# A change to a kernel

A Trainium2 kernel in raw Bass. Each change is traced through the code before it is run; then its result is given, and at the end why.

## The inputs

From the reference program:

~~~python
kernel_name = 'mk_prb_d1_jaxref_r4_306c30'
_drawn_inputs = setup_inputs
def setup_inputs(seed: int=0):
    np.random.seed(seed)
    _w = jnp.asarray
    def _L0_attn_setup():
        import jax, jax.numpy as jnp
        import numpy as np
        import math
        NH, NKV, D = (32, 8, 128)
        def _alibi_slopes(n):
            cp2 = 2 ** math.floor(math.log2(n))
            base = 2.0 ** (-8.0 / cp2)
            slopes = base ** np.arange(1, cp2 + 1, dtype=np.float32)
            if cp2 != n:
                extra_base = 2.0 ** (-4.0 / cp2)
                extra = extra_base ** np.arange(1, 1 + 2 * (n - cp2), 2, dtype=np.float32)
                slopes = np.concatenate([slopes, extra])
            return slopes.astype(np.float32)
        key = jax.random.key(seed)
        k1, k2, k3 = jax.random.split(key, 3)
        B, S, H = (4, 256, 1024)
        qkv_out = NH * D + 2 * NKV * D
        return {'hidden_states': jax.random.normal(k1, (B, S, H), jnp.float32) * 0.02, 'w_qkv': jax.random.normal(k2, (H, qkv_out), jnp.float32) * 0.02, 'w_o': jax.random.normal(k3, (NH * D, H), jnp.float32) * 0.02}
    _L0_attn_in = _L0_attn_setup()
    def _L0_ffn_setup():
        import jax, jax.numpy as jnp
        import numpy as np
        RANKS = (8, 16, 32, 64)
        TOPK = 1
        SCALING = 1.0 / 4
        key = jax.random.key(seed)
        ks = jax.random.split(key, 7)
        D_IN, D_OUT, MAX_R, N_RANKS = (1024, 1024, 64, len(RANKS))
        B_, S_ = (4, 512)
        return {'hidden_states': jax.random.normal(ks[0], (B_, S_, D_IN), jnp.float32), 'W': jax.random.normal(ks[1], (D_OUT, D_IN), jnp.float32) * 0.02, 'b': jax.random.normal(ks[2], (D_OUT,), jnp.float32) * 0.02, 'A': jax.random.normal(ks[3], (MAX_R, D_IN), jnp.float32) * 0.02, 'B': jnp.zeros((D_OUT, MAX_R), jnp.float32) + jax.random.normal(ks[4], (D_OUT, MAX_R), jnp.float32) * 0.02, 'gate_w': jax.random.normal(ks[5], (N_RANKS, D_IN), jnp.float32) * 0.02, 'gate_b': jax.random.normal(ks[6], (N_RANKS,), jnp.float32) * 0.02}
    _L0_ffn_in = _L0_ffn_setup()
    _d = {'L0_attn_hidden_states': _L0_attn_in['hidden_states'], 'L0_attn_w_qkv': _L0_attn_in['w_qkv'], 'L0_attn_w_o': _L0_attn_in['w_o'], 'L0_ffn_W': _L0_ffn_in['W'], 'L0_ffn_b': _L0_ffn_in['b'], 'L0_ffn_A': _L0_ffn_in['A'], 'L0_ffn_B': _L0_ffn_in['B'], 'L0_ffn_gate_w': _L0_ffn_in['gate_w'], 'L0_ffn_gate_b': _L0_ffn_in['gate_b']}
    _x0 = _d['L0_attn_hidden_states']
    _d['L0_attn_hidden_states'] = jax.random.normal(jax.random.fold_in(jax.random.key(seed), 1), (4, 512, 1024), dtype=_x0.dtype)
    del _x0
    return _d
def setup_inputs(seed=0):
    import zlib
    import numpy as np
    out = dict(_drawn_inputs(seed))
    spreads = {}
    factors = {'L0_ffn_b': 3.562, 'L0_ffn_gate_b': 25.518}
    for name, (base, spread) in spreads.items():
        noise = np.random.default_rng([zlib.crc32(name.encode()), seed]).standard_normal(out[name].shape)
        drawn = base * np.exp(spread * noise) if base else spread * noise
        out[name] = jnp.asarray(drawn.astype(out[name].dtype))
    for name, factor in factors.items():
        out[name] = (out[name] * factor).astype(out[name].dtype)
    return out
~~~

## The kernel

This version passes the check below. Parts that the changes do not touch are left out, as marked.

~~~python
from contextlib import ExitStack
import numpy as np
import concourse.bass as bass
from concourse import mybir
ALU = mybir.AluOpType
ACT = mybir.ActivationFunctionType
AX = mybir.AxisListType
F32 = mybir.dt.float32
F32R = mybir.dt.float32r
P = 128
HIDDEN = 1024
HEADS = 32
KV_HEADS = 8
G = HEADS // KV_HEADS
D = 128
BATCH = 4
SEQ = 512
# ... lines 18 to 26 left out
PAIRS = BATCH // 2
TT = 8
KT = 4
QT = SEQ // P
NP = QT * (QT + 1) // 2 * P
OFF = [P * (i * (i + 1) // 2) for i in range(QT)]
TOFF = {0: 0, 1: 512, 3: 896, 2: 1024}
MATRICES = 7
VALUES, KEYS, FFN, Q0, Q1, Q2, Q3 = range(MATRICES)
QUERIES = {Q0: 0, Q1: 1, Q2: 2, Q3: 3}
STEPS = 7
STARTS = (0, 1, 3)
LAST = Q3
TOTAL = PAIRS * MATRICES * STEPS
UNITS = BATCH * HEADS
EARLY = 6
SETS = UNITS // G
PARTS = 2 * STEPS
SHARES = (range(0, 4), range(4, 7), range(7, 11), range(11, 14))
OUT_SUMS = ((0, 3), (0, 2), (0, 6), (0, 4), (1, 3), (1, 2), (1, 6), (1, 4))
# ... lines 47 to 61 stand in the diff
        base = 16512
        def at(name, offset, shape, dt=F32):
            return nc.alloc_sbuf_tensor_at(name, shape, dt, offset=base + offset)
        def sem(name):
            return ctx.enter_context(nc.semaphore(name))
        K = 1024
        x_hi = at("x_hi", 0, [P, STEPS, KT, SEQ], F32R)
        x_lo = at("x_lo", 56 * K, [P, STEPS, KT, SEQ], F32R)
        x_raw = at("x_raw", 56 * K, [P, STEPS, KT, SEQ])
        w_hi = at("w_hi", 112 * K, [P, 3, 1024], F32R)
        w_lo = at("w_lo", 124 * K, [P, 3, 1024], F32R)
        raw = [at(f"raw{i}", (136 + 8 * i) * K, [P, KT * 512]) for i in range(4)]
        res_a = at("res_a", 168 * K, [P, 4, 512])
        res_b = at("res_b", 176 * K, [P, 4, 512])
        res_hi = at("res_hi", 184 * K, [P, 4, 512], F32R)
        lora_hi = at("lora_hi", 184 * K, [P, HIDDEN], F32R)
        lora_lo = at("lora_lo", 188 * K, [P, HIDDEN], F32R)
        lora_raw = at("lora_raw", 176 * K, [P, HIDDEN])
        rows = at("rows", 16 * K, [P, TT, HIDDEN])
        ag_raw = at("ag_raw", 192 * K, [P, 8 * AG])
        ag_hi = at("ag_hi", 192 * K + 2176, [P, 8 * AG], F32R)
        ag_lo = at("ag_lo", 192 * K + 4352, [P, 8 * AG], F32R)
        ag_rows = at("ag_rows", 192 * K + 6528, [P, 1024])
        ag_out = at("ag_out", 192 * K + 10624, [P, TT, AG])
        u_mask = at("u_mask", 192 * K, [P, TT, R])
        u_hi = at("u_hi", 192 * K + 2176, [P, 1024], F32R)
# ... lines 88 to 93 stand in the diff
        moments = at("moments", rest + 640, [P, TT, 2])
        rstd = at("rstd", rest + 704, [P, TT])
        root = at("root", rest + 736, [P, TT])
# ... lines 97 to 104 left out
        row_inv = at("row_inv", rest + 1632, [P, QT])
        d_mask = at("d_mask", rest + 1664, [P, QT, R])
# ... lines 107 to 121 stand in the diff
        op_raw = [at(f"op_raw{i}", place_, [P, 2, P]) for i, place_ in enumerate(places)]
        op_raw[6] = at("op_last", rest + 1664, [P, 2, P])
        acc = at("acc", 180 * K, [P, ACC_PLACES, 2, HIDDEN])
        qk_s = nc.dram_tensor("qk_s", (BATCH, HEADS + KV_HEADS, P, 2, SEQ), F32).ap()
# ... lines 126 to 131 stand in the diff
        score_bank = {3: ps_c[:, :], 2: ps_b[:, 0:3 * P], 0: ps_a[:, 0:P], 1: ps_a[:, 2 * P:4 * P]}
        score_rest = ps_a[:, P:2 * P]
# ... lines 134 to 160 left out
        s_bank = sem("s_bank")
# ... lines 162 to 187 left out
        s_u_hi = sem("s_u_hi")
        s_u_lo = sem("s_u_lo")
# ... lines 190 to 199 stand in the diff
        s_neg_max = sem("s_neg_max")
        s_exp = sem("s_exp")
# ... lines 202 to 211 left out
        s_fill = sem("s_fill")
# ... lines 213 to 215 left out
        def number(pr, m, st):
            return (pr * MATRICES + m) * STEPS + st
# ... lines 218 to 250 left out
        def unit(n):
            return n // (2 * G) % PAIRS, n // GROUP_UNITS, n // G % 2, n % G
        def fills(n):
            s, c = (n - 2) // G - 1, (n - 2) % G
            if s < 0 or s >= SETS:
                return []
            return [(s, part // STEPS, part % STEPS) for part in SHARES[c]]
        def shaped(n):
            s, c = (n - 1) // G - 1, (n - 1) % G
            if not 0 <= s < SETS:
                return s, [], []
            return s, [OUT_SUMS[i] for i in SUM_SHARES[c]], list(SHARES[c])
        def at_blocks(s, tile):
            one, two = at_raw[s % 2]
            first, second = slice(tile * P, (tile + 1) * P), slice((tile + 2) * P, (tile + 3) * P)
            return one[:, :, first], two[:, :, first], one[:, :, second], two[:, :, second]
        def op_source(s, part):
            tile, k = part // STEPS, part % STEPS
            b11, b21, _, b22 = at_blocks(s, tile)
# ... lines 270 to 295 stand in the diff
            sp.dma_start(ident[:, :], consts[:, SEQ:SEQ + P]).then_inc(s_ident, 16)
            def tokens(pr, t):
                if pr:
                    sp.wait_ge(s_bank, 4 * (number(pr - 1, LAST, t + 2) + 1))
                for j in range(2):
                    sp.dma_start(rows[:, 2 * t + j, :],
                                 x[bass.ds((pr * 2 + j) * SEQ + t * P, P), :]).then_inc(s_rows[2 * t + j], 16)
            def weights(pr, m, i, st):
# ... lines 304 to 309 stand in the diff
            tokens(0, 2)
            tokens(0, 3)
            for i in range(1, 4):
                weights(0, 0, i, None)
            for pr in range(PAIRS):
# ... lines 315 to 360 stand in the diff
                (pr, _, b, _), tile = unit(p // 2 * G), p % 2
                if p >= ACC_PLACES:
# ... lines 363 to 366 left out
            def put_out(p):
                (pr, g, b, _), tile = unit(p // 2 * G), p % 2
                sp.wait_ge(s_acc, STEPS * (p + 1))
                for half in range(2):
                    to = out if g == GROUPS - 1 else acc_s
# ... lines 372 to 385 left out
            sp.wait_ge(s_bank, 4 * (number(PAIRS - 1, LAST, 2) + 1))
            for n in range(UNITS):
# ... lines 388 to 397 left out
                sp.dma_start(q[:, n % 2].bitcast(F32), qk_s[pr * 2 + b, g * G + h]).then_inc(s_q[n % 2], 16)
                if h == 0:
                    if n >= 2 * G:
                        sp.wait_ge(s_o, (n - G) // 2)
                    sp.dma_start(v[:, s % 2].bitcast(F32),
                                 v_s[pr * 2 + b, g].rearrange("p l t d -> p l (t d)")).then_inc(s_v[s % 2], 16)
                if n == 0:
                    sp.wait_ge(s_bank, 4 * (number(PAIRS - 1, LAST, 4) + 1))
                    sp.dma_start(dist[:, :], consts[:, 0:SEQ]).then_inc(s_dist, 16)
# ... lines 407 to 410 left out
            for i in range(ACC_PLACES):
                sp.wait_ge(s_out[i], 32 * len(range(i, 2 * SETS, ACC_PLACES)))
        @block.gpsimd
        def _(pool):
            pool.dma_start(gbias[:, :], gate_b.partition_broadcast(P)).then_inc(s_const, 16)
            pool.dma_start(slopes[:, :], consts[:, SEQ + P:SEQ + P + HEADS]).then_inc(s_const, 16)
            pool.dma_start(lora_raw[0:LK, :], w_lora).then_inc(s_lora_raw, 16)
            def differences(pr, t):
                i, mine = pr * QT + t, slice(t * P, (t + 1) * P)
# ... lines 420 to 423 left out
                nc.gpsimd.tensor_tensor(t3, b22, t3, ALU.subtract).then_inc(s_t, 1)
                nc.gpsimd.tensor_tensor(t2, b22, t1, ALU.subtract).then_inc(s_t, 1)
                if pr and t == 0:
                    pool.wait_ge(s_bank, 4 * number(pr, VALUES, 0))
                pool.wait_ge(s_x_raw, 3 * i + 3)
                pool.wait_ge(s_t, 3 * i + 2)
                nc.gpsimd.tensor_tensor(t4, b21, t2, ALU.subtract).then_inc(s_t, 1)
            differences(0, 0)
            def store(m, pr, i, j, level, source, signal):
# ... lines 433 to 438 left out
                first = (HEADS if m == KEYS else 8 * QUERIES[m]) + 4 * i
# ... lines 440 to 444 left out
            for pr in range(PAIRS):
                for m in range(MATRICES):
# ... lines 447 to 455 left out
                    if m == FFN:
# ... lines 457 to 465 left out
                        pool.wait_ge(s_drain_v, drained(number(pr, m, 1), 3)[1])
# ... lines 467 to 469 left out
                        pool.wait_ge(s_drain_v, drained(number(pr, m, 4), 3)[1])
                        pool.dma_start(block_of(acc_s, pr, 1, 1), res_a[:, :, :]).then_inc(s_store_a, 16)
                        pool.wait_ge(s_drain_v, drained(number(pr, m, 5), 3)[1])
# ... lines 473 to 475 left out
                        pool.wait_ge(s_drain_v, drained(number(pr, m, 6), 3)[1])
# ... lines 477 to 486 left out
                    pool.wait_ge(s_drain_v, drained(number(pr, m, 6), 3)[1])
                    store(m, pr, 1, 0, 1, res_b[:, :, :], s_store_b)
                    if m == LAST and pr + 1 < PAIRS:
                        differences(pr + 1, 0)
            def out_sum(s, tile, k):
                b11, b21, b12, b22 = at_blocks(s, tile)
                to = op_raw[k][:, :, :]
                first, second = {3: (b12, b11), 2: (b22, op_raw[3][:, :, :]), 4: (b22, b12),
                                 6: (b21, op_raw[2][:, :, :])}[k]
                if k == 6 and (s or tile):
                    pool.wait_ge(s_op_lo, op_used(s, tile * STEPS + k))
                elif s or tile:
                    pool.wait_ge(s_fill, op_used(s, tile * STEPS + k))
                if k in (2, 6):
                    pool.wait_ge(s_op_sum, len(OUT_SUMS) * s + OUT_SUMS.index((tile, {2: 3, 6: 2}[k])) + 1)
                nc.gpsimd.tensor_tensor(to, first, second, ALU.subtract).then_inc(s_op_sum, 1)
            def out_low(s, part):
                if s or part >= STEPS:
                    pool.wait_ge(s_fill, op_used(s, part))
# ... lines 506 to 531 stand in the diff
                    if s == 0:
                        pool.wait_ge(s_bias, G)
                    pool.wait_ge(s_at_raw, G // 2 * (s + 1))
                for tile, k in new_sums:
# ... lines 536 to 543 stand in the diff
                (st_hi, st_lo), (mv_hi, mv_lo) = st, mv
                pe.matmul(to, st_hi, mv_hi, start=start, stop=False, skip_group_check=True)
                pe.matmul(to, st_hi, mv_lo, start=False, stop=False, skip_group_check=True)
                return pe.matmul(to, st_lo, mv_hi, start=False, stop=stop, skip_group_check=True)
            def operand(n, kt, s):
                _, m, st = place(n)
                slot, at_ = (2 * n + kt // 2) % 3, 512 * (kt % 2)
                if m in (VALUES, FFN):
                    mine, whole = slice(s * P, (s + 1) * P), slice(at_, at_ + 512)
                    return ((x_hi[:, st, kt, mine], x_lo[:, st, kt, mine]),
                            (w_hi[:, slot, whole], w_lo[:, slot, whole]))
                mine = slice(at_ + s * P, at_ + (s + 1) * P)
                return ((w_hi[:, slot, mine], w_lo[:, slot, mine]),
                        (x_hi[:, st, kt, :], x_lo[:, st, kt, :]))
# ... lines 558 to 562 left out
            def lora(to, s, half, operands):
                mine, cols = slice(s * P, (s + 1) * P), slice(half * 512, (half + 1) * 512)
# ... lines 565 to 569 left out
            def step(pr, m, st):
# ... lines 571 to 575 left out
                for kt in range(KT):
                    if kt % 2 == 0:
                        weights_ready(n, kt // 2)
                        if m == VALUES and st >= 2:
                            pe.wait_ge(s_x_lo, 10 * pr + 2 * (st - 2) + kt // 2 + 1)
                    if kt == 2:
                        between(pr, m, st)
                    for s in range(4):
# ... lines 584 to 596 left out
                        if kt == KT - 1:
                            last.then_inc(s_bank, 1)
            def turn(pr, t):
                for c, bank in enumerate(turned(pr, t)):
# ... lines 601 to 603 left out
                    if t == 0 and pr:
                        pe.wait_ge(*drained(number(pr, VALUES, 0) - 2, c))
                    if t == 1 and pr:
                        pe.wait_ge(*drained(number(pr, VALUES, 0) - 1, c))
# ... lines 608 to 615 left out
            def first_tile(pr, t):
# ... lines 617 to 627 left out
                last.then_inc(s_bank, 1)
# ... lines 629 to 686 left out
            def scores(n):
# ... lines 688 to 691 left out
                for c, i in enumerate((3, 2, 0, 1)):
# ... lines 693 to 696 left out
                    cut, keys = slice(i * P, (i + 1) * P), slice(0, (i + 1) * P)
# ... lines 698 to 721 left out
            def attend(n):
                s, first = n // G, n - 1
                if first % G == 0:
                    pe.wait_ge(s_v[s % 2], 16 * (s // 2 + 1))
                pe.wait_ge(s_pt_lo, 3 * n + 3)
                if first >= 2:
                    pe.wait_ge(s_at_raw, first // 2)
                for half, js in enumerate(((0, 1), (0, 1, 3, 2))):
                    for j in js:
                        tile = slice(j * P, (j + 1) * P)
                        since, until = max(2 * half, j), 2 * half + 2
                        cols = slice(TOFF[j] + (since - j) * P, TOFF[j] + (until - j) * P)
                        to = o_banks[half][:, :].rearrange("p (u c) -> p u c", u=2)[:, :, (since - 2 * half) * P:2 * P]
                        last = product(to, (v[:, s % 2, 0, tile], v[:, s % 2, 1, tile]),
                                       (pt_hi[:, :, cols], pt_lo[:, :, cols]), j == 0, j == js[-1])
                last.then_inc(s_o, 1)
            def fill_in(s, tile, k):
# ... lines 739 to 752 stand in the diff
            for pr in range(PAIRS):
                first_step(pr)
                for m in range(MATRICES):
                    for st in range(1 if m == VALUES else 0, STEPS):
                        after_between(pr, m, st)
                        step(pr, m, st)
            for n in range(UNITS + G + 2):
# ... lines 760 to 764 left out
                if n == 1:
                    pe.wait_ge(*drained(TOTAL - 2, 3))
                    for s in range(4):
                        pe.wait_ge(*drained(TOTAL - 1, s))
# ... lines 769 to 777 left out
        def _(act):
            def high(to, source, signal):
                nc.scalar.activation(to, source, ACT.Copy).then_inc(signal, 1)
            def weights(n, half):
# ... lines 782 to 785 left out
                if before >= 0:
                    if before % 2:
                        act.wait_ge(s_bank, 4 * (before // 2 + 1))
# ... lines 789 to 806 left out
            def turned_tile(pr, t):
                i, mine = pr * QT + t, slice(t * P, (t + 1) * P)
# ... lines 809 to 814 left out
            def second_tile(pr, t):
                i, mine = pr * QT + t, slice(t * P, (t + 1) * P)
# ... lines 817 to 831 left out
            def leave(n):
# ... lines 833 to 835 left out
                if st in (0, 2, 3):
# ... lines 837 to 841 left out
                    for s in range(4):
                        act.wait_ge(s_bank, 4 * n + s + 1)
                        high(res[:, s, :], bank_of(n, s)[:, :], s_drain_a)
                    return
                i = {1: 0, 4: 1, 5: 2, 6: 3}[st]
                if st == 6:
                    act.wait_ge(s_store_h, stores_h(pr, m, 3))
                    act.wait_ge(s_res_lo, 3 * plain(pr, m) + 3)
                    for s in range(4):
                        act.wait_ge(s_bank, 4 * n + s + 1)
# ... lines 852 to 901 left out
            def outputs(n):
                s = n // G
                act.wait_ge(s_o, (n + 1) // 2)
                if s >= 2:
                    act.wait_ge(s_op_lo, PARTS * (s - 1))
# ... lines 907 to 909 left out
                for half, bank in enumerate(o_banks):
                    last = nc.scalar.activation(at_raw[s % 2][n % G // 2][:, :, half * 2 * P:(half + 1) * 2 * P],
# ... lines 912 to 919 left out
            def out_high(s, part):
                k = part % STEPS
                if s or part >= STEPS:
                    act.wait_ge(s_fill, op_used(s, part))
                if k in (0, 1, 5):
                    act.wait_ge(s_at_raw, G // 2 * (s + 1))
# ... lines 926 to 939 stand in the diff
            turned_tile(0, 0)
            normalised(0, 1)
# ... lines 942 to 945 left out
            for pr in range(PAIRS):
                operands(pr)
                for m in range(MATRICES):
                    for st in range(STEPS):
                        n = number(pr, m, st)
                        weights(n + 1, 0)
                        later_operand(pr, m, st, 0)
                        if m or st:
# ... lines 954 to 962 stand in the diff
                if 3 <= n < UNITS + 2 and n % 2:
                    outputs(n - 2)
# ... lines 965 to 970 left out
                        exponential(n, c)
                for part in new:
# ... lines 973 to 980 stand in the diff
            def link(ins):
                links[0] += 1
                ins.then_inc(s_link, 1)
                dve.wait_ge(s_link, links[0])
            def low(to, source, high, signal):
                nc.vector.tensor_tensor(to, source, high.bitcast(F32), ALU.subtract).then_inc(signal, 1)
            def weights(n, half):
                if n >= TOTAL:
                    return
                dve.wait_ge(s_w_hi, split(n, half))
                low(w_lo[:, (2 * n + half) % 3, :], raw[WEIGHT[place(n)[2]]][:, half * 1024:(half + 1) * 1024],
                    w_hi[:, (2 * n + half) % 3, :], s_w_lo)
            def deviation(pr, t):
# ... lines 994 to 1003 left out
                nc.vector.tensor_scalar(root[:, two], moments[:, two, 1], EPS, None, ALU.add).then_inc(s_var, 1)
# ... lines 1005 to 1015 left out
            def turned_tile(pr, t):
                i, mine = pr * QT + t, slice(t * P, (t + 1) * P)
                b11 = in_tiles(turned(pr, t)[0])
                dve.wait_ge(s_x_raw, 3 * i + 1)
                nc.vector.tensor_tensor(x_raw[:, 3, :, mine], x_raw[:, 4, :, mine], b11, ALU.subtract).then_inc(s_t1, 1)
                dve.wait_ge(s_x0_hi, i + 1)
                low(x_lo[:, 0, :, mine], b11, x_hi[:, 0, :, mine], s_x0_lo)
            def second_tile(pr, t):
                i, mine = pr * QT + t, slice(t * P, (t + 1) * P)
# ... lines 1025 to 1035 left out
            def later_operand(pr, m, st, half):
# ... lines 1037 to 1039 left out
                part = slice(2 * half, 2 * half + 2)
                low(x_lo[:, st + 1, part, :], x_raw[:, st + 1, part, :], x_hi[:, st + 1, part, :], s_x_lo)
            def weight_sums(pr, m, st):
                a11, a12, a21, a22 = (r[:, :] for r in raw)
                g = pr * MATRICES + m
                if st == 0:
                    dve.wait_ge(s_raw[2], 16 * (g + 1))
                    dve.wait_ge(s_raw[3], 16 * (2 * g + 1))
                    nc.vector.tensor_tensor(a22, a21, a22, ALU.add).then_inc(s_sum, 1)
                    dve.wait_ge(s_sum, sums(pr, m) + 1)
                    nc.vector.tensor_tensor(a21, a11, a21, ALU.subtract).then_inc(s_sum, 1)
                    dve.wait_ge(s_w_lo, split(number(pr, m, 0), 1))
                    dve.wait_ge(s_sum, sums(pr, m) + 2)
                    nc.vector.tensor_tensor(a11, a22, a11, ALU.subtract).then_inc(s_sum, 1)
                if st == 1:
                    dve.wait_ge(s_w_lo, split(number(pr, m, 1), 1))
                    dve.wait_ge(s_sum, sums(pr, m) + 3)
                    nc.vector.tensor_tensor(a12, a12, a11, ALU.subtract).then_inc(s_sum, 1)
            def add(res, n, s):
                dve.wait_ge(s_bank, 4 * n + s + 1)
                nc.vector.tensor_tensor(res[:, s, :], bank_of(n, s)[:, :], res[:, s, :], ALU.add).then_inc(s_drain_v, 1)
            def leave(n):
# ... lines 1062 to 1078 left out
                if st == 6:
                    dve.wait_ge(s_store_b, stores_r(pr, m, 1))
                    for s in range(4):
                        dve.wait_ge(s_last_hi, 4 * plain(pr, m) + s + 1)
                        low(res_b[:, s, :], bank_of(n, s)[:, :], res_hi[:, s, :], s_drain_v)
# ... lines 1084 to 1146 left out
            def gate_scores():
# ... lines 1148 to 1151 left out
                nc.vector.tensor_tensor(d, z, gate_col[:, 0].unsqueeze(2).to_broadcast([P, TT, E]),
                                        ALU.subtract).then_inc(s_gate, 1)
# ... lines 1154 to 1164 left out
            def gate_masks():
# ... lines 1166 to 1179 left out
                nc.vector.tensor_tensor(d_mask[:, :, :], u_mask[:, 0:QT, :], u_mask[:, QT:TT, :],
                                        ALU.subtract).then_inc(s_u, 1)
            def bias_of(h):
                nc.vector.tensor_scalar(bias[:, h, :], dist[:, :], slopes[:, h:h + 1], None, ALU.mult).then_inc(s_bias, 1)
            def next_bias(g, h):
                dve.wait_ge(s_bias, (g - 1) * G + h + 1)
                nc.vector.tensor_scalar(bias[:, h, :], bias[:, h, :], slopes[:, g * G + h:g * G + h + 1], None,
                                        ALU.mult).then_inc(s_bias, 1)
            def maxima(n):
                pr, g, b, h = unit(n)
                dve.wait_ge(s_bias, g * G + h + 1)
                if n >= 2:
                    dve.wait_ge(s_pt, 3 * (n - 1))
                for c, i in enumerate(SCORES):
# ... lines 1194 to 1196 left out
                    if i == 1:
                        first = probs[:, n % 2, 0:P]
                        nc.vector.tensor_tensor(first, score_rest, bias[:, h, SEQ - P:SEQ], ALU.add).then_inc(s_rest, 1)
# ... lines 1200 to 1202 left out
                    nc.vector.tensor_tensor_reduce(
                        out=to, in0=score_bank[i], in1=added, scale=-SCALE, scalar=3e38,
                        op0=ALU.add, op1=ALU.min, accum_out=neg_max[:, i:i + 1]).then_inc(s_neg_max, 1)
# ... lines 1206 to 1219 left out
            def transposed(n):
                for i, (ps, to, width) in enumerate(t_banks):
                    dve.wait_ge(s_pt_hi, 3 * n + i + 1)
                    low(pt_lo[:, n % 2, to:to + width], ps[:, 0:width], pt_hi[:, n % 2, to:to + width], s_pt_lo)
            def add_fill(s, tile, k):
                p = 2 * s + tile
                f = STEPS * p + k
                half, second = {0: (0, 0), 1: (0, 0), 2: (0, 1), 3: (1, 1), 4: (1, 1), 5: (0, 1), 6: (1, 0)}[k]
                dve.wait_ge(s_acc_in[p % ACC_PLACES], 32 * (p // ACC_PLACES + 1))
                dve.wait_ge(s_fill, f + 1)
                before = f - {1: 1, 4: 1, 5: 3}.get(k, 7)
                if before >= 0:
# ... lines 1232 to 1243 stand in the diff
            reciprocals(0, 1)
            turned_tile(0, 0)
# ... lines 1246 to 1249 left out
            for pr in range(PAIRS):
                operands(pr)
                for m in range(MATRICES):
                    for st in range(STEPS):
                        n = number(pr, m, st)
# ... lines 1255 to 1259 left out
                            weight_sums(pr, m, st)
                        if m or st:
# ... lines 1262 to 1272 stand in the diff
                if 1 <= n < UNITS:
                    maxima(n)
                for f in todo[:1]:
# ... lines 1276 to 1289 stand in the diff
    dist = np.where(rel >= 0, np.sqrt(np.maximum(rel, 0).astype(np.float32)), np.float32(MASKED))
    slopes = np.float32(2.0 ** (-8.0 / HEADS)) ** np.arange(1, HEADS + 1, dtype=np.float32)
    ratios = slopes.astype(np.float64)
    ratios[G:] = ratios[G:] / ratios[:-G]
    ratios[:G] /= -SCALE
# ... lines 1295 to 1298 left out
def kernel(L0_attn_hidden_states, L0_attn_w_qkv, L0_attn_w_o, L0_ffn_W, L0_ffn_b, L0_ffn_A, L0_ffn_B,
# ... lines 1300 to 1305 left out
    matrices = {VALUES: w_qkv[:, 5], KEYS: w_qkv[:, 4], FFN: np.asarray(L0_ffn_W).T,
                Q0: w_qkv[:, 0], Q1: w_qkv[:, 1], Q2: w_qkv[:, 2], Q3: w_qkv[:, 3]}
# ... lines 1308 to 1323 left out
~~~

## The check

Each version is built for the chip and then run in the instruction-level simulator with its race detector on. The run must end, and the outputs must be finite and agree with the reference within bounds. A version can fail by a data race, a semaphore race, a deadlock, NaN or inf, wrong values, a read of memory that it has not written, or a refusal by the build. The simulator fills memory that was never written with NaN and refuses most reads of bytes that still belong to an earlier tile.

## Change 1, to the kernel above

~~~diff
--- before.py
+++ after.py
@@ -47,15 +47,13 @@
 SUM_SHARES = (range(0, 3), range(3, 4), range(4, 7), range(7, 8))
 GROUPS = KV_HEADS
 GROUP_UNITS = SETS // GROUPS * G
-WO_SUMS = (4, 2, 5, 3)
-WO_SUMS_IN = {6: (4, 2), 7: (5,), 8: (3,)}
-WO_HIGHS = (1, 2, 0, 6, 3, 4, 5)
-HIGHS_IN = {6: (1,), 7: (2,), 8: (0, 6), 9: (3, 4), 10: (5,)}
-WO_LOWS = (1, 0, 6, 2, 3, 4, 5)
-LOWS_EARLY = {9: (2,), 10: (4,)}
-LOWS_LAST = {6: (1,), 8: (0, 6), 9: (3,), 10: (5,)}
-WO_PLACES = 9
-WO_TURNS = (2, 1, 3, 0, 4, 6, 5)
+QUARTERS = 4 * KV_HEADS
+JOBS = QUARTERS * STEPS
+WO_ORDER = (6, 1, 0, 4, 2, 5, 3)
+STEP_JOBS = (0, 5, 4, 7, 7, 4, 3)
+LAST_JOBS = (1, 5, 4, 7, 4, 2, 0)
+SLOTS = 4
+WO_PLACES = 11
 ACC_PLACES = 3
 def block_program(nc, x, w_all, w_o, w_ag, w_lora, gate_b, consts, out):
     with ExitStack() as ctx:
@@ -88,6 +86,8 @@
         u_lo = at("u_lo", 192 * K + 6528, [P, 1024], F32R)
         d_hi = at("d_hi", 192 * K, [P, 512], F32R)
         d_lo = at("d_lo", 192 * K + 10624, [P, 512], F32R)
+        wp_raw = [at(f"wp_raw{i}", (192 + i) * K, [P, 256]) for i in range(4)]
+        wp = at("wp", 196 * K, [P, SLOTS, 2, 256], F32R)
         rest = 192 * K + 12800
         ident = at("ident", rest, [P, P])
         stats = at("stats", rest + 512, [P, 2, 2, 6])
@@ -107,15 +107,13 @@
         q = at("q", 0, [P, 2, 2, SEQ], F32R)
         k = at("k", 8 * K, [P, 2, 2, SEQ], F32R)
         v = at("v", 16 * K, [P, 2, 2, SEQ], F32R)
-        wo_raw = [at(f"wo_raw{i}", (24, 28, 42, 46)[i] * K, [P, 1024]) for i in range(4)]
         at_raw = [[at(f"at_raw{i}{j}", ((50, 165), (169, 173))[i][j] * K, [P, 2, SEQ]) for j in range(2)] for i in range(2)]
         dist = at("dist", 32 * K, [P, SEQ])
-        bias = at("bias", 34 * K, [P, G, SEQ])
+        bias = at("bias", 24 * K, [P, G, SEQ])
         probs = at("probs", 56 * K, [P, 2, NP])
         pt_hi = at("pt_hi", 66 * K, [P, 2, NP], F32R)
         pt_lo = at("pt_lo", 76 * K, [P, 2, NP], F32R)
-        wo = at("wo", 86 * K, [P, WO_PLACES, 2, 1024], F32R)
-        wo_sum = at("wo_sum", 86 * K, [P, WO_PLACES, 2, 1024])
+        wo = [at(f"wo{i}", place_ * K, [P, 2, 1024], F32R) for i, place_ in enumerate((*range(86, 158, 8), 34, 42))]
         op_hi = at("op_hi", 158 * K, [P, STEPS, 2, P], F32R)
         places = [i * K for i in (177, 178, 179, 54, 55, 32, 33)]
         op_lo = [at(f"op_lo{i}", place_, [P, 2, P], F32R) for i, place_ in enumerate(places)]
@@ -126,6 +124,7 @@
         v_s = nc.dram_tensor("v_s", (BATCH, KV_HEADS, P, 2, QT, D), F32).ap()
         acc_s = nc.dram_tensor("acc_s", (TOKENS, HIDDEN), F32).ap()
         lora_s = nc.dram_tensor("lora_s", (2, LK, HIDDEN), F32).ap()
+        wo_s = nc.dram_tensor("wo_s", (KV_HEADS, STEPS, P, 2, 1024), F32).ap()
         banks = [ctx.enter_context(nc.psum_tensor(f"ps{i}", [P, 512], F32)) for i in range(8)]
         ps_c, ps_b, ps_a, ps_t0, ps_t1, ps_o = banks[0:6]
         fill = banks[6:8]
@@ -190,10 +189,12 @@
         s_q = [sem(f"s_q{i}") for i in range(2)]
         s_k = [sem(f"s_k{i}") for i in range(2)]
         s_v = [sem(f"s_v{i}") for i in range(2)]
-        s_wo_raw = [sem(f"s_wo_raw{i}") for i in range(4)]
-        s_wo_sum = sem("s_wo_sum")
-        s_wo_hi = sem("s_wo_hi")
-        s_wo_lo = sem("s_wo_lo")
+        s_wp_raw = [sem(f"s_wp_raw{i}") for i in range(4)]
+        s_wp_sum = sem("s_wp_sum")
+        s_wp_hi = sem("s_wp_hi")
+        s_wp_lo = sem("s_wp_lo")
+        s_wp_out = [sem(f"s_wp_out{i}") for i in range(SLOTS)]
+        s_wo = [sem(f"s_wo{i}") for i in range(STEPS)]
         s_bias = sem("s_bias")
         s_scores = sem("s_scores")
         s_rest = sem("s_rest")
@@ -270,26 +271,28 @@
             return {0: b11, 1: b21, 5: b22}.get(k, op_raw[k][:, :, :])
         def op_used(s, part):
             return PARTS * s + part - STEPS + 1
-        def making(n, table):
-            group, place_ = (n + G) // GROUP_UNITS, (n + G) % GROUP_UNITS
-            return [(group, i) for i in table.get(place_, ())] if group < GROUPS else []
-        def summed(group, step):
-            return len(WO_SUMS) * group + WO_SUMS.index(step) + 1
-        def made(group, step):
-            return STEPS * group + WO_HIGHS.index(step) + 1
-        def low_made(group, step):
-            return STEPS * group + WO_LOWS.index(step) + 1
+        def jobs(pr, m, st, part=None):
+            if m not in QUERIES:
+                return []
+            first, count = 0, 0
+            for m_ in range(Q0, m + 1):
+                for st_ in range(STEPS if m_ < m else st + 1):
+                    first += count
+                    count = (LAST_JOBS if m_ == LAST else STEP_JOBS)[st_]
+            per_pair = JOBS // PAIRS
+            mine = [pr * per_pair + j for j in range(first, min(first + count, per_pair))]
+            half = (len(mine) + 1) // 2
+            return mine if part is None else mine[:half] if part == 0 else mine[half:]
+        def wp_source(step):
+            return wp_raw[{0: 0, 1: 1, 6: 3, 4: 2, 2: 3, 5: 1, 3: 0}[step]][:, :]
         def wo_place(group, step):
-            return (STEPS * group + WO_TURNS.index(step)) % WO_PLACES
+            return (STEPS * group + step) % WO_PLACES
         def used(group, step):
-            turn_ = STEPS * group + WO_TURNS.index(step) - WO_PLACES
+            turn_ = STEPS * group + step - WO_PLACES
             if turn_ < 0:
-                return s_bank, 4 * TOTAL
+                return None
             last = SETS // GROUPS * (turn_ // STEPS + 1) - 1
-            return s_fill, PARTS * last + STEPS + WO_TURNS[turn_ % STEPS] + 1
-        def wo_source(group, step):
-            return {0: wo_raw[0][:, :], 1: wo_raw[1][:, :], 6: wo_raw[3][:, :], 4: wo_raw[2][:, :],
-                    5: wo_raw[1][:, :]}.get(step, wo_sum[:, wo_place(group, step), 1])
+            return PARTS * last + STEPS + turn_ % STEPS + 1
         block = ctx.enter_context(nc.Block())
         @block.sync
         def _(sp):
@@ -304,6 +307,28 @@
                 if st is not None:
                     sp.wait_ge(s_w_lo, split(number(pr, m, 0) + st, 1))
                 sp.dma_start(raw[i][:, :], w_all[m, i]).then_inc(s_raw[i], 16)
+            def quarter(c, i):
+                group, part = c // 4, c % 4
+                head = group * G + 2 * (i % 2) + part // 2
+                first = (i // 2) * 512 + (part % 2) * 256
+                sp.dma_start(wp_raw[i][:, :], w_o[bass.ds(head * P, P), first:first + 256]).then_inc(s_wp_raw[i], 16)
+            def operands_out(pr, m, st):
+                if m == Q0 and st == 0:
+                    sp.wait_ge(s_bank, 4 * (number(pr, FFN, STEPS - 1) + 1))
+                    for i in range(4):
+                        quarter(pr * QUARTERS // PAIRS, i)
+                for j in jobs(pr, m, st):
+                    c, i = j // STEPS, j % STEPS
+                    part = slice(c % 4 * 256, (c % 4 + 1) * 256)
+                    sp.wait_ge(s_wp_lo, j + 1)
+                    sp.dma_start(wo_s[c // 4, WO_ORDER[i], :, :, part], wp[:, j % SLOTS].bitcast(F32)
+                                 ).then_inc(s_wp_out[j % SLOTS], 16)
+                    if i >= 3 and (c + 1) % (QUARTERS // PAIRS):
+                        sp.wait_ge(s_wp_sum, 4 * (c + 1))
+                        quarter(c + 1, {3: 2, 4: 3, 5: 1, 6: 0}[i])
+            def operands_are_out(count):
+                for i in range(SLOTS):
+                    sp.wait_ge(s_wp_out[i], 16 * len(range(i, count, SLOTS)))
             tokens(0, 0)
             tokens(0, 1)
             weights(0, 0, 0, None)
@@ -315,46 +340,56 @@
                 for m in range(MATRICES):
                     if m == VALUES:
                         sp.wait_ge(s_xt, 2 * TT * (pr + 1))
+                        operands_are_out(JOBS // PAIRS * pr)
                         sp.dma_start(ag_raw[:, :], w_ag).then_inc(s_ag_raw, 16)
                     follow = None if pr == PAIRS - 1 and m == MATRICES - 1 else (m + 1) % MATRICES
+                    operands_out(pr, m, 0)
                     if follow is not None:
                         sp.wait_ge(s_sum, sums(pr, m) + 4)
                         sp.wait_ge(s_w_lo, split(number(pr, m, 2), 1))
                         sp.dma_start(raw[0][:, :], w_all[follow, 0]).then_inc(s_raw[0], 16)
+                    operands_out(pr, m, 1)
                     sp.wait_ge(s_w_lo, split(number(pr, m, 3), 1))
                     sp.dma_start(raw[3][:, :], w_all[m, 3]).then_inc(s_raw[3], 16)
                     if m == LAST and follow is not None:
                         tokens(pr + 1, 0)
+                    operands_out(pr, m, 2)
                     if follow is not None:
                         sp.wait_ge(s_w_lo, split(number(pr, m, 4), 1))
                         sp.dma_start(raw[2][:, :], w_all[follow, 2]).then_inc(s_raw[2], 16)
                         if m == LAST:
                             tokens(pr + 1, 1)
+                    operands_out(pr, m, 3)
+                    if follow is not None:
                         sp.wait_ge(s_w_lo, split(number(pr, m, 5), 1))
                         sp.dma_start(raw[1][:, :], w_all[follow, 1]).then_inc(s_raw[1], 16)
                         if m == LAST:
                             tokens(pr + 1, 2)
+                    operands_out(pr, m, 4)
+                    if follow is not None:
                         sp.wait_ge(s_w_lo, split(number(pr, m, 6), 1))
                         sp.dma_start(raw[3][:, :], w_all[follow, 3]).then_inc(s_raw[3], 16)
                         if m == LAST:
                             tokens(pr + 1, 3)
-            def out_block(group, i):
-                half, pair = i // 2, i % 2
-                head = group * G + 2 * pair
-                sp.dma_start(wo_raw[i][:, :].rearrange("p (h c) -> p h c", h=2),
-                             w_o[bass.ds(head * P, 2 * P), half * 512:(half + 1) * 512].rearrange("(h p) c -> p h c", p=P)
-                             ).then_inc(s_wo_raw[i], 16)
+                    operands_out(pr, m, 5)
+                    operands_out(pr, m, 6)
+            def out_operand(group, step):
+                if used(group, step) is not None:
+                    sp.wait_ge(s_fill, used(group, step))
+                sp.dma_start(wo[wo_place(group, step)][:, :, :].bitcast(F32), wo_s[group, step]).then_inc(s_wo[step], 16)
             def out_weights(n):
                 if n in (1, 2):
-                    sp.wait_ge(s_bank, 4 * TOTAL)
-                    for i in ((0, 2), (1, 3))[n - 1]:
-                        out_block(0, i)
-                group = n // GROUP_UNITS
-                if n % GROUP_UNITS == 2 * G + 2 and group + 1 < GROUPS:
-                    sp.wait_ge(s_wo_lo, STEPS * (group + 1))
-                    sp.wait_ge(s_wo_sum, len(WO_SUMS) * (group + 1))
-                    for i in range(4):
-                        out_block(group + 1, i)
+                    if n == 1:
+                        sp.wait_ge(s_bank, 4 * TOTAL)
+                        operands_are_out(JOBS)
+                    for step in (range(0, 4), range(4, STEPS))[n - 1]:
+                        out_operand(0, step)
+                group, since = n // GROUP_UNITS, n % GROUP_UNITS
+                if since == 6 and group:
+                    for step in range(4, STEPS):
+                        out_operand(group, step)
+                if since in range(10, 14) and group + 1 < GROUPS:
+                    out_operand(group + 1, since - 10)
             def sums_home(pr, b, t):
                 return bass.ds((pr * TT + b * QT + t) * P, P)
             def take_in(p):
@@ -506,26 +541,6 @@
                 pool.wait_ge(s_op_hi, PARTS * s + part + 1)
                 nc.gpsimd.tensor_tensor(op_lo[part % STEPS][:, :, :], op_source(s, part),
                                         op_hi[:, part % STEPS].bitcast(F32), ALU.subtract).then_inc(s_op_lo, 1)
-            def wo_sums(group, step):
-                a11, a12, a21, a22 = (r[:, :] for r in wo_raw)
-                s2, s1 = (wo_source(group, i) for i in (2, 3))
-                to, first, second, op = {4: (a21, a11, a21, ALU.subtract), 2: (s2, a22, a21, ALU.subtract),
-                                         5: (a12, a12, s2, ALU.subtract), 3: (s1, s2, a11, ALU.add)}[step]
-                if step == 4:
-                    pool.wait_ge(s_wo_raw[0], 16 * (group + 1))
-                    pool.wait_ge(s_wo_raw[2], 16 * (group + 1))
-                if step == 2:
-                    pool.wait_ge(s_wo_raw[3], 16 * (group + 1))
-                if step in (2, 3):
-                    pool.wait_ge(*used(group, step))
-                if step != 4:
-                    pool.wait_ge(s_wo_sum, summed(group, 4 if step == 2 else 2))
-                if step == 5:
-                    pool.wait_ge(s_wo_lo, low_made(group, 1))
-                for i in range(4):
-                    cut = slice(i * 256, (i + 1) * 256)
-                    last = nc.gpsimd.tensor_tensor(to[:, cut], first[:, cut], second[:, cut], op)
-                last.then_inc(s_wo_sum, 1)
             for n in range(UNITS + G + 2):
                 s, new_sums, new = shaped(n)
                 if new_sums:
@@ -536,8 +551,6 @@
                     out_sum(s, tile, k)
                 for part in new:
                     out_low(s, part)
-                for group, step in making(n, WO_SUMS_IN):
-                    wo_sums(group, step)
         @block.tensor
         def _(pe):
             def product(to, st, mv, start, stop):
@@ -739,14 +752,14 @@
                 f = PARTS * s + tile * STEPS + k
                 home = wo_place(s // (SETS // GROUPS), k)
                 if s % (SETS // GROUPS) == 0 and tile == 0:
-                    pe.wait_ge(s_wo_lo, low_made(s // (SETS // GROUPS), k))
+                    pe.wait_ge(s_wo[k], 16 * (s // (SETS // GROUPS) + 1))
                 pe.wait_ge(s_op_lo, f + 1)
                 if f >= 2:
                     pe.wait_ge(s_acc, f - 1)
                 for kt in range(2):
                     cols = slice(kt * 512, (kt + 1) * 512)
                     last = product(fill[f % 2][:, :], (op_hi[:, k, kt, :], op_lo[k][:, kt, :]),
-                                   (wo[:, home, 0, cols], wo[:, home, 1, cols]), kt == 0 and k in STARTS, kt == 1)
+                                   (wo[home][:, 0, cols], wo[home][:, 1, cols]), kt == 0 and k in STARTS, kt == 1)
                 last.then_inc(s_fill, 1)
             pe.wait_ge(s_ident, 16)
             turn(0, 0)
@@ -926,14 +939,15 @@
                 else:
                     act.wait_ge(s_op_sum, len(OUT_SUMS) * s + OUT_SUMS.index((part // STEPS, k)) + 1)
                 high(op_hi[:, k], op_source(s, part), s_op_hi)
-            def out_split(group, step):
-                act.wait_ge(*used(group, step))
-                if step in WO_SUMS:
-                    act.wait_ge(s_wo_sum, summed(group, step))
+            def job(j):
+                c, step = j // STEPS, WO_ORDER[j % STEPS]
+                if j >= SLOTS:
+                    act.wait_ge(s_wp_out[j % SLOTS], 16 * (j // SLOTS))
+                if step in (0, 1, 6):
+                    act.wait_ge(s_wp_raw[{0: 0, 1: 1, 6: 3}[step]], 16 * (c + 1))
                 else:
-                    i = {0: 0, 1: 1, 6: 3}[step]
-                    act.wait_ge(s_wo_raw[i], 16 * (group + 1))
-                high(wo[:, wo_place(group, step), 0], wo_source(group, step), s_wo_hi)
+                    act.wait_ge(s_wp_sum, 4 * c + (4, 2, 5, 3).index(step) + 1)
+                high(wp[:, j % SLOTS, 0], wp_source(step), s_wp_hi)
             deviation(0, 0)
             normalised(0, 0)
             deviation(0, 1)
@@ -954,9 +968,13 @@
                             leave(n - 1)
                         gate_ends(pr, m, st)
                         later_operand(pr, m, st, 1)
+                        for j in jobs(pr, m, st, 0):
+                            job(j)
                         weights(n + 1, 1)
                         gate_parts(pr, m, st)
                         ahead(pr, m, st)
+                        for j in jobs(pr, m, st, 1):
+                            job(j)
                 leave(number(pr, MATRICES - 1, STEPS - 1))
             for n in range(UNITS + G + 2):
                 s, _, new = shaped(n)
@@ -973,8 +991,6 @@
                     out_high(s, part)
                 if EARLY <= n < UNITS:
                     normalise(n)
-                for part in making(n, HIGHS_IN):
-                    out_split(*part)
         @block.vector
         def _(dve):
             links = [0]
@@ -1232,12 +1248,23 @@
                     dve.wait_ge(s_acc, before + 1)
                 to = acc[:, p % ACC_PLACES, second, half * 512:(half + 1) * 512]
                 nc.vector.tensor_tensor(to, fill[f % 2][:, :], to, ALU.add).then_inc(s_acc, 1)
-            def out_split(group, step):
-                dve.wait_ge(s_wo_hi, made(group, step))
-                if step == 2:
-                    dve.wait_ge(s_wo_sum, len(WO_SUMS) * (group + 1))
-                home = wo_place(group, step)
-                low(wo[:, home, 1], wo_source(group, step), wo[:, home, 0], s_wo_lo)
+            def job(j):
+                c, i = j // STEPS, j % STEPS
+                dve.wait_ge(s_wp_hi, j + 1)
+                if WO_ORDER[i] in (2, 3, 4, 5):
+                    dve.wait_ge(s_wp_sum, 4 * c + (4, 2, 5, 3).index(WO_ORDER[i]) + 1)
+                low(wp[:, j % SLOTS, 1], wp_source(WO_ORDER[i]), wp[:, j % SLOTS, 0], s_wp_lo)
+                if i != 2:
+                    return
+                a11, a12, a21, a22 = (r[:, :] for r in wp_raw)
+                dve.wait_ge(s_wp_raw[2], 16 * (c + 1))
+                nc.vector.tensor_tensor(a21, a11, a21, ALU.subtract).then_inc(s_wp_sum, 1)
+                dve.wait_ge(s_wp_lo, j + 1)
+                dve.wait_ge(s_wp_sum, 4 * c + 1)
+                nc.vector.tensor_tensor(a22, a22, a21, ALU.subtract).then_inc(s_wp_sum, 1)
+                dve.wait_ge(s_wp_sum, 4 * c + 2)
+                nc.vector.tensor_tensor(a12, a12, a22, ALU.subtract).then_inc(s_wp_sum, 1)
+                nc.vector.tensor_tensor(a11, a22, a11, ALU.add).then_inc(s_wp_sum, 1)
             deviation(0, 0)
             reciprocals(0, 0)
             deviation(0, 1)
@@ -1262,11 +1289,15 @@
                             results(n - 1)
                         gate_ends(pr, m, st)
                         later_operand(pr, m, st, 1)
+                        for j in jobs(pr, m, st, 0):
+                            job(j)
                         weights(n + 1, 1)
                         if st == 0:
                             weight_sums(pr, m, st)
                         gate_parts(pr, m, st)
                         ahead(pr, m, st)
+                        for j in jobs(pr, m, st, 1):
+                            job(j)
                 leave(number(pr, MATRICES - 1, STEPS - 1))
             for n in range(UNITS + G + 2):
                 todo = fills(n)
@@ -1276,14 +1307,10 @@
                     add_fill(*f)
                 if 1 <= n <= UNITS:
                     transposed(n - 1)
-                for part in making(n, LOWS_EARLY):
-                    out_split(*part)
                 if n < UNITS:
                     inverses(n)
                 for f in todo[1:]:
                     add_fill(*f)
-                for part in making(n, LOWS_LAST):
-                    out_split(*part)
 def constants():
     row = np.arange(P)[:, None]
     rel = row - (np.arange(SEQ)[None, :] - (SEQ - P))
~~~

### Trace

1. The hunks in order.
- Constants: WO_SUMS, HIGHS_IN, LOWS and WO_TURNS go. QUARTERS = 32, JOBS = 224, WO_ORDER, STEP_JOBS, LAST_JOBS, SLOTS = 4 and WO_PLACES = 11 come in.
- SBUF: new `wp_raw` (4 x 1 KiB at 192K) and `wp` (8 KiB at 196K). `bias` moves to 24K, and `wo` becomes eleven 8 KiB tensors.
- DRAM: new `wo_s`.
- Semaphores: the `s_wo_*` set is replaced by `s_wp_raw`, `s_wp_sum`, `s_wp_hi`, `s_wp_lo`, `s_wp_out` and `s_wo`.
- Helpers: `jobs`, `wp_source`, `wo_place`, `used`.
- SP: `quarter`, `operands_out`, `operands_are_out`, `out_operand`, with calls to `operands_out` set between the raw reloads.
- Pool: `wo_sums` is removed.
- PE: `fill_in` waits on `s_wo[k]` and reads `wo[home]`.
- ACT and DVE: `job(j)` is called twice in each projection step, and `out_split` is removed.

2. Space. `wp` ends at 196K + 8K = 204K, and `rest` is 204.5K, so they are disjoint. `bias` is 4 x 2 KiB = 24K to 32K, against `dist` at 32K to 34K. `wo9` is 34K to 42K and `wo10` is 42K to 50K, with `at_raw` starting at 50K. The nine others run from 86K to 158K, where `op_hi` starts. Nothing overlaps here.

3. Do `wp_raw` and `wp` clobber the gate buffers at 192K? `quarter` for each pair follows `sp.wait_ge(s_bank, 4 * (number(pr, FFN, STEPS - 1) + 1))`, after PE's FFN products. For pair 1, `operands_are_out(JOBS // PAIRS * pr)` stands before the `ag_raw` load. That closes the two boundaries as far as the printed lines show; the gate code is left out.

4. Algebra and layout. Old block i held heads 2*(i%2)+h and columns (i//2)*512 + c at flat h*512+c. `quarter` takes h = part//2 and column offset (part%2)*256, and stores at part*256, which is the same layout. The sums are a21 = a11-a21, a22 = a22-a21, a12 = a12-a22 and a11 = a22+a11, as `wo_sums` had them. `wp_source` maps 4, 2, 5, 3 to raw 2, 3, 1, 0, and `(4, 2, 5, 3).index` matches the increment order. The values agree.

5. Do the in-place sums on VectorE race? The Trainium skill, in the VectorE page, says that DRAIN does not protect a same-engine read after write. Here a22 waits `s_wp_sum` 4c+1, while a12 and a11 follow 4c+2. The low reads finish under `s_wp_lo` j+1. Each dependence has its semaphore.

6. Job counts. STEP_JOBS sums to 30 and LAST_JOBS to 23, so a pair would have 113, cut to 112 by `min`. In Q0 the steps hold: st1 0-4, st2 5-8, st3 9-15, st4 16-22, st5 23-26, st6 27-29. Q1 starts at 30: st1 30-34, st2 35-38, st3 39-45, st4 46-52. A count of 7 gives `half` = 4, so part 0 of Q1 st3 is 39, 40, 41, 42.

7. Slot reuse. `act.wait_ge(s_wp_out[j % SLOTS], 16 * (j // SLOTS))` needs the store of job j-4. Where does SP stand while ACT and DVE run part 0 of step st? Before `operands_out(pr, m, 3)` SP executes `sp.wait_ge(s_w_lo, split(number(pr, m, 4), 1))` and the raw[2] reload. That low is made in step 3 by DVE's `weights(n + 1, 1)`, which follows `for j in jobs(pr, m, st, 0): job(j)`. So during part 0 SP cannot have entered `operands_out` of the same step. A part 0 of at most four jobs needs only stores of earlier steps, so the slots alone do not jam.

8. Does part 0 need a quarter reload issued from inside that same step? Reloads are issued by `quarter(c + 1, {3: 2, 4: 3, 5: 1, 6: 0}[i])`, after the store of job i. The next quarter's job 0 (step 6) needs raw3, issued at i=4, which is three jobs earlier. Job 1 needs raw1 from i=5 and job 2 needs raw0 from i=6, also three earlier. The distance is 3 while part 0 may hold 4, so the residues decide.

9. Q0 st3: jobs 9 to 12 have i = 2, 3, 4, 5. The fourth is i=5, whose source is a sum in loaded data. Q0 st4: 16 to 19 also have i = 2, 3, 4, 5. Steps with 5 jobs have a part 0 of 3, so their third job looks back before the step. Q0 passes through.

10. Q1 st3 in pair 0: jobs 39, 40, 41, 42 have (c, i) = (5,4), (5,5), (5,6), (6,0). ACT's job 42 is step 6 and executes `act.wait_ge(s_wp_raw[3], 16 * 7)`. Quarters 0 to 5 have given 96. `quarter(6, 3)` is issued by SP only after the store of job 39, inside `operands_out(0, Q1, 3)`.

11. SP at that time is before that call, in the wait for `split(number(0, Q1, 4), 1)`, since `follow` is Q2 and not None. The body of `split` is left out, but DVE's `weights` uses the same `split(n, half)` as its `s_w_hi` threshold for the matching half and signals `s_w_lo` once per half. The value therefore needs low (step 4, half 1). DVE reaches it only after its own job 42, which begins with `dve.wait_ge(s_wp_hi, 43)`. ACT gives that increment only after `s_wp_raw[3]` reaches 112.

12. The circle is SP on `s_w_lo`, DVE on `s_wp_hi`, ACT on `s_wp_raw[3]`, and that DMA on SP. Could another party break it? Part 1 and `weights(n + 1, 1)` come later on both engines in program order. `quarter` is called elsewhere only at Q0 st 0. The earlier increments of `s_wp_raw[3]` stop at 96. Nothing breaks it, and no timing changes it.

13. The remaining places. `out_operand` for turns 11 and up waits `s_fill`. `used(1, 4)` has turn 0, giving PARTS*last + STEPS + 1, the second tile's use of that place. PE waits `s_wo[k]` for each group. Removing Pool's sums leaves no wait on the old semaphores in the printed lines. These stand behind the stop in any case.

14. Weighing: the one fault found is the wait cycle in pair 0, Q1, step 3, certain on every schedule and met before any attention output. No data race was found ahead of it. The forecast is that the run stops with SP, ACT and DVE blocked.

Verdict before the run: it deadlocks (chance of passing: 5 in 100).

### Result

The version deadlocked.

~~~text
DeadlockException: Deadlock detected!
simulate(): machine quiescent with 47 timeline(s) still parked — deadlock:
  core 0 I-19486: parked on SemWait { wait: SyncWait { sync_type: semaphore, id: 172, ant_name: Some("s_wp_raw3"), wait_mode: sem_ge_imm, wait_value: Some(112), wait_reg: None }, receive_overhead_ns: 8 }
  core 0 I-1999: parked on SemWait { wait: SyncWait { sync_type: semaphore, id: 137, ant_name: Some("s_res_hi"), wait_mode: sem_ge_imm, wait_value: Some(11), wait_reg: None }, receive_overhead_ns: 8 }
  core 0 I-25613: parked on SemWait { wait: SyncWait { sync_type: semaphore, id: 174, ant_name: Some("s_wp_hi"), wait_mode: sem_ge_imm, wait_value: Some(43), wait_reg: None }, receive_overhead_ns: 7 }
  core 0 I-332: parked on SemWait { wait: SyncWait { sync_type: semaphore, id: 132, ant_name: Some("s_w_lo"), wait_mode: sem_ge_imm, wait_value: Some(66), wait_reg: None }, receive_overhead_ns: 0 }
[cut]
~~~

## Trying a fix

Steps 10 to 12 found it: ACT parks on `s_wp_raw3` 112 in job 42, DVE on `s_wp_hi` 43, SP on `s_w_lo` 66, and Pool probably on `s_res_hi` 11. The printout is cut. Part 0 must stay within the reload distance of three, so `half` needs a cap.

~~~diff
--- before.py
+++ after.py
@@ -282,5 +282,5 @@
             per_pair = JOBS // PAIRS
             mine = [pr * per_pair + j for j in range(first, min(first + count, per_pair))]
-            half = (len(mine) + 1) // 2
+            half = min((len(mine) + 1) // 2, 3)
             return mine if part is None else mine[:half] if part == 0 else mine[half:]
         def wp_source(step):
~~~

Part 0 now holds at most three jobs, so each reload or slot it needs follows a store of an earlier step. The fourth job moves behind `weights(n + 1, 1)`, whose low lets SP into `operands_out`. ACT, DVE and SP share `jobs`, so the order stays one. Only the seven-job steps change. The risk is what the deadlock hid: the token waits in the last matrix, the gate buffers at 192K and the attention loads, partly in lines left out. Chance of passing: 82 in 100.

The patched version passed the check.

The pass confirms that a part 0 of three jobs lets every reload arrive; the patched version was not run on a chip. It cures the fault. It gives up the fourth job's place ahead of `weights(n + 1, 1)`, also where the residues were harmless, as in Q0. "Part 0 must stay" is too strong: SP storing those jobs before its low wait would also do. Pool on `s_res_hi` was guessed.

## Why change 1 failed

The rule comes from the printed program order: a load may not be issued behind a wait whose increment stands behind that load's consumer. Before the change, the output-weight loads and their splits ran in the attention loop, so no projection wait needed an increment that stood behind one of their consumers. The Trainium skill's page on debugging hangs names an unsatisfiable set of semaphore waits as a cause, so a chip would hang too.

The trace in hindsight. The forecast was right, and steps 7, 8 and 10 to 12 decided it. Step 2's "Nothing overlaps here" holds only for the pairs it names: `acc` at 180K is 24 KiB long and so covers `wp_raw` and `wp`, which share that space with it in time.

Step 7's "SP cannot have entered `operands_out` of the same step" is too general. It holds where a wait for a low made in that step stands before the call. None does in steps 0 and 6, and in the last matrix of pair 1, where `follow` is None, only step 2 has one. The steps that jam have that wait.

The result settles the doubt in step 11, where the body of `split` is left out: the printed 66 equals 2 * 32 + 2, the count for half 1 of step 4. Step 3 rests partly on left-out gate code, and the failing run did not reach step 13's reuse of the `wo` places. The patched version ran through both and passed, which clears them in the simulator only.

To carry over. When jobs are inserted on compute engines ahead of the work that a DMA-issuing queue waits for, list for each inserted job the load it needs and check that the queue issues it before that wait. Do this for every residue of the job count, as Q1's step 3 put a new quarter's first job fourth in part 0 and Q0's did not. Q1's step 4 would do the same with job 49, and steps 3 and 4 of Q2 would put a job with i = 2 fourth, whose reload of `wp_raw[0]` also follows a job of that part 0.
